# A change to a kernel

A Trainium2 kernel in raw Bass. Each change is traced through the code before it is run; then its result is given, and at the end why.

## The inputs

From the reference program:

~~~python
kernel_name = 'mk_hybrid_d2_jaxref_r8_e9b8e3'
~~~

The reference program's inputs, by name, type and shape:

~~~text
L0_attn_a_x: float32 [4, 1024, 128]
L0_attn_a_ln_gamma: float32 [128]
L0_attn_a_ln_beta: float32 [128]
L0_attn_a_W_up: float32 [128, 128]
L0_attn_a_b_up: float32 [128]
L0_attn_a_conv_w: float32 [64, 1, 3]
L0_attn_a_conv_b: float32 [64]
L0_attn_a_W_delta: float32 [64, 64]
L0_attn_a_b_delta: float32 [64]
L0_attn_a_W_B: float32 [64, 32]
L0_attn_a_W_C: float32 [64, 32]
L0_attn_a_A_log: float32 [64, 32]
L0_attn_a_D: float32 [64]
L0_attn_a_W_down: float32 [64, 128]
L0_attn_a_b_down: float32 [128]
L0_attn_b_W: float32 [128, 128]
L0_ffn_w_router: float32 [128]
L0_ffn_W_qkv: float32 [384, 128]
L0_ffn_W_out: float32 [128, 128]
L0_ffn_g1: float32 [128]
L0_ffn_g2: float32 [128]
L0_ffn_W1: float32 [341, 128]
L0_ffn_W2: float32 [341, 128]
L0_ffn_W3: float32 [128, 341]
L1_attn_a_WQ: float32 [128, 128]
L1_attn_a_WK: float32 [128, 128]
L1_attn_a_WV: float32 [128, 128]
L1_attn_a_WO: float32 [128, 128]
L1_attn_b_ln_g: float32 [128]
L1_attn_b_ln_b: float32 [128]
L1_attn_b_W_in: float32 [512, 128]
L1_attn_b_W_x: float32 [96, 256]
L1_attn_b_W_dt: float32 [256, 64]
L1_attn_b_b_dt: float32 [256]
L1_attn_b_W_out: float32 [128, 256]
L1_attn_b_conv_w: float32 [256, 1, 4]
L1_attn_b_conv_b: float32 [256]
L1_attn_b_A_log: float32 [256, 16]
L1_attn_b_D_param: float32 [256]
L1_attn_b_alpha: float32 [1]
L1_ffn_wqkv: float32 [2, 128, 1536]
L1_ffn_q_scale: float32 [2, 64]
L1_ffn_k_scale: float32 [2, 64]
L1_ffn_wo: float32 [2, 512, 128]
L1_ffn_ln_g: float32 [2, 128]
L1_ffn_ln_b: float32 [2, 128]
L1_ffn_w1: float32 [2, 128, 682]
L1_ffn_b1: float32 [2, 682]
L1_ffn_w2: float32 [2, 341, 128]
L1_ffn_b2: float32 [2, 128]
~~~

## The kernel

This version passes the check below. Parts that the changes do not touch are left out, as marked.

~~~python
from contextlib import ExitStack
import numpy as np
import concourse.bass as bass
from concourse import mybir
F32 = mybir.dt.float32
BF16 = mybir.dt.bfloat16
U32 = mybir.dt.uint32
ALU = mybir.AluOpType
ACT = mybir.ActivationFunctionType
AX_X = mybir.AxisListType.X
P = 128
D = 128
BATCH, SEQ = 4, 1024
TOK = BATCH * SEQ
TILES = TOK // P
TPB = SEQ // P
BANK = 512
MASKED = -1.0e30
STAGES = (1, 2, 3, 4, 5, 6, 7, 8)
class Count:
    def __init__(self, sem):
        self.sem, self.base = sem, 0
    def at(self, n):
        return self.base + n
# ... lines 25 to 28 left out
def layernorm(k, second_eps=None, pool_first=None, sp_first=None):
# ... lines 30 to 32 left out
    stats, moments, factor = (k.count(n) for n in ("ln_stats", "ln_moments", "ln_factor"))
    STEPS = 4 if second_eps is None else 9
    with ExitStack() as mem:
        def sb(name, shape):
            return mem.enter_context(nc.sbuf_tensor(k.name("ln_" + name), [P, TILES] + shape, F32))
        ST, MV = sb("stats", [6]), sb("moments", [2])
        VAR, RSTD, VAR2, RSTD2, LESS, SHIFT = (sb(n, []) for n in ("var", "rstd", "var2", "rstd2", "less", "shift"))
        block = mem.enter_context(nc.Block())
# ... lines 41 to 44 left out
        def of_act(t):
            return second_eps is None and t % 2 == 1
# ... lines 47 to 66 left out
        def _(sp):
            if sp_first:
                sp_first(sp)
        @block.scalar
        def _(act):
            for q in range(BATCH):
                act.wait_ge(factor.sem, factor.at(STEPS * (q + 1)))
                for t in tiles(q):
                    if second_eps is not None:
                        act.activation(k.ZZ[:, t, :], X[:, t, :], ACT.Identity, scale=RSTD2[:, t:t + 1], bias=SHIFT[:, t:t + 1])
                    elif of_act(t):
                        act.activation(k.Zpad[:, k.zindex(t), :], X[:, t, :], ACT.Identity, scale=RSTD[:, t:t + 1], bias=SHIFT[:, t:t + 1])
        @block.gpsimd
        def _(pool):
# ... lines 81 to 83 left out
            for q in range(BATCH):
# ... lines 85 to 90 left out
                if second_eps is not None:
# ... lines 92 to 96 left out
                    pool.tensor_scalar(row(VAR, q), row(VAR2, q), 1.0, second_eps, ALU.mult, ALU.add).then_inc(factor.sem, 1)
# ... lines 98 to 103 left out
                pool.tensor_tensor(row(SHIFT, q), row(LESS, q), row(RSTD if second_eps is None else RSTD2, q), ALU.mult).then_inc(factor.sem, 1)
# ... lines 105 to 107 left out
def scan(k, batches, halves_n, delta, du, parts, sel, a_col, fold, diag, u, out, gate, spare):
    nc = k.nc
    J, U = 16, 4
    LEAD = 5
    M = fold.shape[1]
    b_up, c_up, b_copied, decay_up, input_up, scanned, weighted, summed, y_taken = [
        k.count("scan_" + n) for n in ("b_up", "c_up", "b_copied", "decay_up", "input_up", "scanned", "weighted",
                                       "summed", "y_taken")]
    credited = (b_copied, input_up, scanned, weighted, summed, y_taken)
    for s in credited:
        s.passed(U)
    runs = [(b, hf) for b in range(batches) for hf in range(halves_n)]
    with ExitStack() as mem:
        ring = k.arena[4].rearrange("p (r s t) -> p r s t", r=2, t=SEQ)
        ring2 = k.arena6.rearrange("p (r s t) -> p r s t", r=3, t=SEQ)
# ... lines 123 to 127 left out
        block = mem.enter_context(nc.Block())
# ... lines 129 to 134 left out
        def steps(eng, body, begin=None):
            for o in range(len(runs)):
                if begin:
                    begin(o)
                with eng.Fori(0, J // U - 2) as jj:
                    for s in range(U):
                        body(o, jj * U + s, s)
                for j in range(J - 2 * U, J):
                    body(o, j, j % U)
        @block.sync
        def _(sp):
            for s in credited:
                sp.sem_inc(s.sem, U)
        @block.tensor
        def _(pe):
# ... lines 150 to 164 left out
            def body(o, j, s):
# ... lines 166 to 168 left out
                for c in range(2):
                    mm = pe.matmul(bank[6 + c][0:M, :], fold, weight[:, s % 2, c * BANK:(c + 1) * BANK], start=False,
# ... lines 171 to 180 left out
        def _(act):
# ... lines 182 to 186 left out
            def decay_of(o, j, s):
                b, hf = runs[o]
                act.wait_ge(scanned.sem, scanned.at(o * J + j - 1))
                act.activation(decay[:, s % 2], delta(b, hf), ACT.Exp, scale=a_col(hf, j)).then_inc(decay_up.sem, 1)
# ... lines 191 to 201 left out
        def _(pool):
            def body(o, j, s):
                i = o * J + j
                pool.wait_ge(b_copied.sem, b_copied.at(i + 1))
                pool.wait_ge(scanned.sem, scanned.at(i - 1))
                pool.tensor_tensor(inputs[:, s % 2], b_lane[:, s % 2], du(*runs[o]), ALU.mult).then_inc(input_up.sem, 1)
            steps(pool, body)
        @block.vector
        def _(dve):
            def scan_step(o, j, s):
# ... lines 212 to 214 left out
                dve.tensor_tensor_scan(state[s % U], decay[:, s % 2], inputs[:, s % 2], 0.0, ALU.mult, ALU.add).then_inc(
# ... lines 216 to 220 left out
            def body(o, j, s):
# ... lines 222 to 227 left out
                dve.tensor_tensor(weight[:, s % 2], state[s % U], two(2 + 2 * (s % 2)), ALU.mult).then_inc(weighted.sem, 1)
            scan_step(0, 0, 0)
            steps(dve, body, lambda o: take(o - 1) if o else None)
            take(len(runs) - 1)
    n = len(runs)
    for s in (b_up, c_up, b_copied, decay_up, input_up, scanned, weighted, summed):
        s.passed(n * J)
    y_taken.passed(n)
# ... lines 236 to 243 stand in the diff
    R = A[3][0:DI].rearrange("p (b t) -> p b t", b=BATCH)
    DELTA = A[1].rearrange("p (b t) -> p b t", b=BATCH)
    U = A[0].rearrange("p (b t) -> p b t", b=BATCH)
    DU = A[2].rearrange("p (b t) -> p b t", b=BATCH)
    TMP = A[4].rearrange("p (s t) -> p s t", t=SEQ)
    PARTS = A[5].bitcast(BF16).rearrange("p (m b t) -> p m b t", m=2, b=BATCH)
    NPART = 3 * NS
    bank, psum = k.bank, k.psum
    def two(first):
# ... lines 253 to 259 stand in the diff
                if b:
                    pe.wait_ge(normed.sem, normed.at(b))
                for j in range(TPB):
                    mm = pe.transpose(bank[j // 4][:, P * (j % 4):P * (j % 4 + 1)], k.ZZ[:, b * TPB + j, :], k.ident)
                mm.then_inc(turned.sem, 1)
                pe.wait_ge(normed.sem, normed.at(b + 1))
                if b:
                    pe.wait_ge(left.sem, left.at(b + 1))
                for c in range(2):
# ... lines 269 to 295 left out
        def _(act):
            for b in range(BATCH):
                act.wait_ge(right_up.sem, right_up.at(b + 1))
                act.activation(R[:, b, :], two(4)[0:DI, :], ACT.Silu, bias=w["b_right"]).then_inc(right.sem, 1)
                act.wait_ge(conv.sem, conv.at(KC * (b + 1)))
                act.activation(U[:, b, :], TMP[:, b % 2], ACT.Silu, bias=w["conv_b2"]).then_inc(u_up.sem, 1)
        @block.gpsimd
        def _(pool):
            bias = w["b_down_row"].unsqueeze(1).broadcast_to([P, TPB, D])
            for b in range(BATCH):
                pool.tensor_tensor(k.zpart(b), k.zpart(b), bias, ALU.add).then_inc(resid.sem, 1)
            for b in range(BATCH):
                pool.wait_ge(resid.sem, resid.at(b + 1))
                pool.tensor_tensor(k.xpart(b), k.xpart(b), k.zpart(b), ALU.add)
    names = ("d_up", "b_up", "c_up", "soft", "d_taken", "first", "rest", "mid", "parts", "delta")
# ... lines 311 to 316 stand in the diff
                if b:
                    pe.wait_ge(d_taken.sem, d_taken.at(b))
                    pe.wait_ge(soft.sem, soft.at(3 * b - 2))
                for c in range(2):
                    mm = pe.matmul(bank[c], w["delta2"], U[0:DI, b, c * BANK:(c + 1) * BANK], start=True, stop=True)
                mm.then_inc(d_up.sem, 1)
                for m in range(2):
                    if b:
                        pe.wait_ge(rest.sem, rest.at(2 * (b - 1) + m + 1))
                    for c in range(2):
                        mm = pe.matmul(bank[2 + 2 * m + c][0:NPART, :], w["bc3"][:, m, :], U[0:DI, b, c * BANK:(c + 1) * BANK],
# ... lines 328 to 330 left out
        def _(act):
            for b in range(BATCH):
# ... lines 333 to 338 left out
                act.activation(t, t, ACT.Exp, scale=-1.0).then_inc(soft.sem, 1)
                for m in range(2):
                    act.wait_ge(bc[m].sem, bc[m].at(b + 1))
                    act.activation(PARTS[0:NPART, m, b, :], two(2 + 2 * m)[0:NPART, :], ACT.Copy).then_inc(first.sem, 1)
                for m in range(2):
                    act.wait_ge(rest.sem, rest.at(2 * b + m + 1))
                    act.activation(PARTS[NS:2 * NS, m, b, :], TMP[NS:2 * NS, 2 + m, :], ACT.Copy)
                    act.activation(PARTS[2 * NS:NPART, m, b, :], TMP[2 * NS:NPART, 2 + m, :], ACT.Copy).then_inc(mid.sem, 1)
# ... lines 347 to 349 left out
        def _(dve):
            for b in range(BATCH):
                dve.wait_ge(soft.sem, soft.at(3 * b + 1))
                dve.tensor_scalar(DELTA[:, b, :], two(0), w["b_delta2"], 0.0, ALU.add, ALU.max).then_inc(d_taken.sem, 1)
                for m in range(2):
# ... lines 355 to 358 left out
                    dve.tensor_tensor(TMP[0:NPART, 2 + m, :], two(2 + 2 * m)[0:NPART, :], PARTS[0:NPART, m, b, :],
                                      ALU.subtract).then_inc(rest.sem, 1)
                for m in range(2):
                    dve.wait_ge(mid.sem, mid.at(2 * b + m + 1))
                    dve.tensor_tensor(PARTS[2 * NS:NPART, m, b, :], TMP[2 * NS:NPART, 2 + m, :],
                                      PARTS[2 * NS:NPART, m, b, :], ALU.subtract).then_inc(done.sem, 1)
                dve.wait_ge(d_taken.sem, d_taken.at(b + 1))
                dve.wait_ge(soft.sem, soft.at(3 * b + 3))
                dve.tensor_tensor(DELTA[:, b, :], DELTA[:, b, :], TMP[:, b % 2], ALU.add).then_inc(delta_up.sem, 1)
        @block.gpsimd
        def _(pool):
# ... lines 370 to 389 stand in the diff
    with nc.Block() as block:
        @block.tensor
        def _(pe):
            for b in range(len(batches)):
                if b >= 2:
                    pe.wait_ge(added.sem, added.at(b - 1))
                for j in range(TPB):
                    o = k.bank[2 * (b % 2) + j // 4][:, P * (j % 4):P * (j % 4 + 1)]
                    t = (b * TPB + j) * P
                    for n, (src, wt) in enumerate(zip(sources, weights)):
                        mm = pe.matmul(o, src[:, t:t + P], wt, start=n == 0, stop=n == len(sources) - 1)
                mm.then_inc(up.sem, 1)
        @block.vector
        def _(dve):
            for b, seq in enumerate(batches):
                x = k.X[:, seq * TPB:(seq + 1) * TPB, :]
                y = k.psum[:, 2 * (b % 2) * BANK:(2 * (b % 2) + 2) * BANK].rearrange("p (j d) -> p j d", d=D)
                dve.wait_ge(up.sem, up.at(b + 1))
                if scale is None:
                    dve.tensor_tensor(x, x, y, ALU.add).then_inc(added.sem, 1)
                else:
                    dve.scalar_tensor_tensor(out=x, in0=y, scalar=scale, in1=x, op0=ALU.mult,
                                             op1=ALU.add).then_inc(added.sem, 1)
    for s in (up, added):
        s.passed(len(batches))
def mamba_large(k):
    nc, w, bank, psum = k.nc, k.w, k.bank, k.psum
    HV, KC, NS = 2, 4, 16
    RANK, GAP = 64, 32
    NPART = 3 * GAP
    PAIR = 2
    layernorm(k, second_eps=1e-5)
    FT = k.Zpad.rearrange("p t d -> p (t d)")[:, 0:TOK]
    turned, normed, resid = k.count("m7_turned"), k.count("m7_normed"), k.count("m7_residual")
    with nc.Block() as block:
        @block.gpsimd
        def _(pool):
            for b in range(BATCH):
                pool.tensor_tensor(k.xpart(b), k.xpart(b), k.zpart(b), ALU.add).then_inc(resid.sem, 1)
        @block.tensor
        def _(pe):
            for b in range(BATCH):
                for j in range(TPB):
                    mm = pe.transpose(bank[2 * b + j // 4][:, P * (j % 4):P * (j % 4 + 1)], k.ZZ[:, b * TPB + j, :], k.ident)
                mm.then_inc(turned.sem, 1)
        @block.vector
        def _(dve):
            for b in range(BATCH):
                dve.wait_ge(turned.sem, turned.at(b + 1))
                dve.wait_ge(resid.sem, resid.at(BATCH))
                dve.tensor_scalar(FT[:, b * SEQ:(b + 1) * SEQ], psum[:, 2 * b * BANK:(2 * b + 2) * BANK], w["ln7_g"], w["ln7_b"],
                                  ALU.mult, ALU.add).then_inc(normed.sem, 1)
    def quad(a):
        return a.rearrange("p (h b t) -> p h b t", h=HV, b=PAIR)
    U, DELTA, DU, R = (quad(k.arena[n]) for n in (0, 1, 2, 3))
    LEFT = k.arena_wide[:, 0:HV * PAIR * (SEQ + KC - 1)].rearrange("p (h b t) -> p h b t", h=HV, b=PAIR)
    TMP = quad(k.arena[4])
    REST = k.arena6.rearrange("p (s t) -> p s t", t=SEQ)
    PARTS = k.arena[5].bitcast(BF16)[:, 0:2 * PAIR * SEQ].rearrange("p (m b t) -> p m b t", m=2, b=PAIR)
    def two(first):
        return psum[:, first * BANK:(first + 2) * BANK]
    with ExitStack() as mem:
        selt = mem.enter_context(nc.sbuf_tensor("m7_sel", [NPART, NS * P], BF16))
        loaded = k.count("m7_sel_in")
        with nc.Block() as block:
            @block.sync
            def _(sp):
                sp.dma_start(selt[:, :], k.dram["c_sel7"]).then_inc(loaded.sem, 16)
                sp.wait_ge(loaded.sem, loaded.at(16))
        for pair in range(BATCH // PAIR):
            channels(k, pair, two, FT, LEFT, U, R, TMP, HV, KC, PAIR)
            deltas(k, two, U, DELTA, DU, TMP, REST, PARTS, HV, PAIR, RANK, GAP, NPART)
            scan(k, PAIR, HV, lambda b, hf: DELTA[:, hf, b, :], lambda b, hf: DU[:, hf, b, :],
                 lambda m, b, c: PARTS[0:NPART, m, b, c * BANK:(c + 1) * BANK],
                 lambda j: selt[:, bass.ds(j * P, P)], lambda hf, j: w["A7"][:, hf, bass.ds(j, 1)], k.ident,
                 lambda hf: w["D7"][:, hf, :], lambda b, hf, c: U[:, hf, b, c * BANK:(c + 1) * BANK],
                 lambda b, hf: R[:, hf, b, :], lambda b, hf: R[:, hf, b, :],
                 [k.arena[5][:, n * SEQ:(n + 1) * SEQ] for n in (2, 3)])
            project_back(k, [R[:, hf].rearrange("p b t -> p (b t)") for hf in range(HV)],
                         [w["w7_outT"][:, hf, :] for hf in range(HV)], range(pair * PAIR, (pair + 1) * PAIR), w["alpha"])
def channels(k, pair, two, FT, LEFT, U, R, TMP, HV, KC, PAIR):
    nc, w, bank = k.nc, k.w, k.bank
    left_up, right_up, left, right, conv = cs = [k.count("m7c_" + n) for n in ("left_up", "right_up", "left", "right", "conv")]
    with nc.Block() as block:
        @block.tensor
        def _(pe):
            for b in range(PAIR):
                for q in range(2 * HV):
                    n = b * HV + q % HV
                    if b:
                        done = left if q < HV else right
                        pe.wait_ge(done.sem, done.at((1 if q < HV else 0) + n - HV + 1))
                    for c in range(2):
                        at = (pair * PAIR + b) * SEQ + c * BANK
                        mm = pe.matmul(bank[2 * q + c], w["w7_inT"][:, q * P:(q + 1) * P], FT[:, at:at + BANK], start=True, stop=True)
                    mm.then_inc((left_up if q < HV else right_up).sem, 1)
        @block.vector
        def _(dve):
            dve.memset(LEFT[:, :, :, 0:KC - 1], 0.0).then_inc(left.sem, 1)
            for b in range(PAIR):
                for hf in range(HV):
                    n = b * HV + hf
                    dve.wait_ge(left_up.sem, left_up.at(n + 1))
                    dve.tensor_copy(LEFT[:, hf, b, KC - 1:], two(2 * hf)).then_inc(left.sem, 1)
                    dve.wait_ge(left.sem, left.at(n + 2))
                    acc, taps = TMP[:, hf, b, :], w["conv7_w"][:, hf, :]
                    dve.tensor_scalar(acc, LEFT[:, hf, b, 0:SEQ], taps[:, 0:1], None, ALU.mult).then_inc(conv.sem, 1)
                    for tap in range(1, KC):
                        dve.wait_ge(conv.sem, conv.at(KC * n + tap))
                        dve.scalar_tensor_tensor(out=acc, in0=LEFT[:, hf, b, tap:tap + SEQ], scalar=taps[:, tap:tap + 1],
                                                 in1=acc, op0=ALU.mult, op1=ALU.add).then_inc(conv.sem, 1)
        @block.scalar
        def _(act):
            for b in range(PAIR):
                for hf in range(HV):
                    act.wait_ge(right_up.sem, right_up.at(b * HV + hf + 1))
                    act.activation(R[:, hf, b, :], two(4 + 2 * hf), ACT.Silu).then_inc(right.sem, 1)
                for hf in range(HV):
                    act.wait_ge(conv.sem, conv.at(KC * (b * HV + hf + 1)))
                    act.activation(U[:, hf, b, :], TMP[:, hf, b, :], ACT.Silu, bias=w["conv7_b"][:, hf:hf + 1])
# ... lines 510 to 513 left out
def deltas(k, two, U, DELTA, DU, TMP, REST, PARTS, HV, PAIR, RANK, GAP, NPART):
    nc, w, bank = k.nc, k.w, k.bank
    names = ("t_up", "dt", "d_up", "b_up", "c_up", "size", "decay", "log", "d_taken", "first", "rest", "mid", "parts", "delta")
    t_up, dt_in, d_up, b_up, c_up, size, decay, log, d_taken, first, rest, mid, done, delta_up = [k.count("m7d_" + n) for n in names]
    bc = (b_up, c_up)
    DT = REST[0:RANK, 2:2 + PAIR, :]
    with nc.Block() as block:
        @block.tensor
        def _(pe):
            def part(b, m):
                if b:
                    pe.wait_ge(rest.sem, rest.at(2 * (b - 1) + m + 1))
                for c in range(2):
                    for hf in range(HV):
                        mm = pe.matmul(bank[2 + 2 * m + c][0:NPART, :], w["bc7"][:, m, hf, :],
                                       U[:, hf, b, c * BANK:(c + 1) * BANK], start=hf == 0, stop=hf == HV - 1)
                mm.then_inc(bc[m].sem, 1)
            for b in range(PAIR):
# ... lines 532 to 534 left out
                for c in range(2):
                    for hf in range(HV):
                        mm = pe.matmul(bank[c][0:RANK, :], w["w7_dtin"][:, hf, :], U[:, hf, b, c * BANK:(c + 1) * BANK],
# ... lines 538 to 551 left out
        def _(act):
            def first_part(b, m):
                act.wait_ge(bc[m].sem, bc[m].at(b + 1))
                act.activation(PARTS[0:NPART, m, b, :], two(2 + 2 * m)[0:NPART, :], ACT.Copy).then_inc(first.sem, 1)
            def second_part(b, m):
                act.wait_ge(rest.sem, rest.at(2 * b + m + 1))
                act.activation(PARTS[GAP:2 * GAP, m, b, :], REST[GAP:2 * GAP, m, :], ACT.Copy)
                act.activation(PARTS[2 * GAP:NPART, m, b, :], REST[2 * GAP:NPART, m, :], ACT.Copy).then_inc(mid.sem, 1)
            for b in range(PAIR):
# ... lines 561 to 564 left out
                for hf in range(HV):
                    act.wait_ge(size.sem, size.at(HV * b + hf + 1))
                    act.activation(TMP[:, hf, b, :], TMP[:, hf, b, :], ACT.Exp, scale=-1.0).then_inc(decay.sem, 1)
# ... lines 568 to 574 left out
        def _(dve):
# ... lines 576 to 578 left out
            def leave(b, m):
# ... lines 580 to 583 left out
                dve.tensor_tensor(REST[0:NPART, m, :], two(2 + 2 * m)[0:NPART, :], PARTS[0:NPART, m, b, :],
                                  ALU.subtract).then_inc(rest.sem, 1)
            def third_part(b, m):
                dve.wait_ge(mid.sem, mid.at(2 * b + m + 1))
                dve.tensor_tensor(PARTS[2 * GAP:NPART, m, b, :], REST[2 * GAP:NPART, m, :],
                                  PARTS[2 * GAP:NPART, m, b, :], ALU.subtract).then_inc(done.sem, 1)
            take_dt(0)
            for b in range(PAIR):
                leave(b, 0)
                for hf in range(HV):
                    n = HV * b + hf
                    dve.wait_ge(size.sem, size.at(n + 1))
                    dve.tensor_scalar(DELTA[:, hf, b, :], two(6 * hf), w["b7_dt"][:, hf:hf + 1], 0.0, ALU.add,
# ... lines 597 to 601 left out
                for hf in range(HV):
# ... lines 603 to 605 left out
                    dve.tensor_tensor(DELTA[:, hf, b, :], DELTA[:, hf, b, :], TMP[:, hf, b, :], ALU.add).then_inc(delta_up.sem, 1)
                third_part(b, 1)
        @block.gpsimd
        def _(pool):
            for b in range(PAIR):
                for hf in range(HV):
                    pool.wait_ge(delta_up.sem, delta_up.at(HV * b + hf + 1))
                    pool.tensor_tensor(DU[:, hf, b, :], DELTA[:, hf, b, :], U[:, hf, b, :], ALU.mult)
# ... lines 614 to 626 left out
def turn_stream(k, into, stride, lead):
    nc, bank = k.nc, k.bank
    turned, taken = k.count("turned"), k.count("turned_taken")
    with nc.Block() as block:
        @block.tensor
        def _(pe):
            for b in range(BATCH):
                for j in range(TPB):
                    mm = pe.transpose(bank[2 * b + j // 4][:, P * (j % 4):P * (j % 4 + 1)], k.Zpad[:, k.zindex(b * TPB + j), :], k.ident)
                mm.then_inc(turned.sem, 1)
        def take(eng, copy, b):
            eng.wait_ge(turned.sem, turned.at(b + 1))
            copy(into[:, b * stride + lead:b * stride + lead + SEQ], k.psum[:, 2 * b * BANK:(2 * b + 2) * BANK])
        @block.vector
        def _(dve):
            for b in range(0, BATCH, 2):
                take(dve, dve.tensor_copy, b)
        @block.scalar
        def _(act):
            for b in range(1, BATCH, 2):
                take(act, act.copy, b)
    turned.passed(BATCH)
def band_attention(k):
    nc, w, bank = k.nc, k.w, k.bank
    WIN, KEYS = 64, 256
    layernorm(k)
# ... lines 653 to 655 left out
    qw, q_up, scores, peak, probs, pt, pts, o_up, inverse, relu, added, cleared, resid = [k.count("band_" + n) for n in names]
    credited = (q_up, pts, relu, added, pt, o_up, inverse)
    with ExitStack() as mem:
        def sb(name, shape, dt=F32):
            return mem.enter_context(nc.sbuf_tensor("band_" + name, shape, dt))
        mask = sb("mask", [P, TPB, KEYS], BF16)
        PR, PT, Q, RO = (k.arena[3][:, at:at + 2 * n].rearrange("p (s t) -> p s t", s=2)
                         for at, n in ((0, 3 * P), (6 * P, 3 * P), (12 * P, P), (14 * P, D)))
        low, total, inv = (sb(n, [P, 2]) for n in ("low", "total", "inv"))
        with nc.Block() as block:
            @block.sync
            def _(sp):
                sp.dma_start(mask[:, :, :], k.dram["c_band"].rearrange("p (j c) -> p j c", j=TPB)).then_inc(cleared.sem, 16)
                for s in credited:
                    sp.sem_inc(s.sem, 2)
                sp.wait_ge(cleared.sem, cleared.at(16))
            @block.gpsimd
            def _(pool):
                pool.memset(PR, 0.0)
                pool.memset(ZT, 0.0)
# ... lines 676 to 687 left out
        with nc.Block() as block:
            @block.tensor
            def _(pe):
                def column(i):
                    return i * P + (i // TPB) * (2 * WIN)
                def query(i, s):
                    pe.wait_ge(q_up.sem, q_up.at(i - 1))
                    pe.matmul(bank[s][:, 0:P], w["W_band"], ZT[:, bass.ds(column(i) + WIN, P)], start=True,
                              stop=True).then_inc(qw.sem, 1)
                def score(i, s):
                    pe.wait_ge(q_up.sem, q_up.at(i + 1))
                    pe.matmul(bank[2 + s][:, 0:KEYS], Q[:, s, :], ZT[:, bass.ds(column(i), KEYS)], start=True, stop=False)
# ... lines 700 to 776 left out
            def _(pool):
                for b in range(BATCH):
                    add = pool.tensor_tensor(k.xpart(b), k.xpart(b), k.zpart(b), ALU.add)
                add.then_inc(resid.sem, 1)
def causal_attention(k):
    nc, w, bank = k.nc, k.w, k.bank
    HEADS, HD, STRIP = 16, 8, 32
    GROUPS, IN, PARTS = 4, 4, 3
    ROUNDS, SLOTS = BATCH * GROUPS, 4
# ... lines 786 to 790 left out
    PT = k.big[:, SLOTS * GROUP:(SLOTS + 2) * GROUP].rearrange("p (s h t) -> p s h t", s=2, h=IN)
# ... lines 792 to 802 left out
    layernorm(k, pool_first=clear)
# ... lines 804 to 810 left out
    loaded = [k.count(f"causal_loaded{s}") for s in range(SLOTS)]
    peaks_in = [k.count(f"causal_peaks_in{s}") for s in range(SLOTS)]
    with ExitStack() as mem:
        def sb(name, shape, dt=F32):
            return mem.enter_context(nc.sbuf_tensor("causal_" + name, shape, dt))
# ... lines 816 to 825 left out
        def load_round(sp, r, s):
            for m in range(2):
# ... lines 828 to 830 left out
                for a in range(PARTS):
                    for c in range(PARTS):
                        rows = slice((a * PARTS + c) * HD, (a * PARTS + c + 1) * HD)
                        sp.dma_start(QK[rows, s, m, :].rearrange("e (h t) -> e h t", h=IN), of_round[:, :, a if m else c, :]).then_inc(loaded[s].sem, 16)
        CH = [(c, m) for c in range(TOK // BANK) for m in range(2)]
        with nc.Block() as block:
            @block.sync
            def _(sp):
                for m in range(2):
                    sp.dma_start(mask[:, m, :], k.dram["c_causal"] if m == 0 else k.dram["c_causal_turned"]).then_inc(cleared.sem, 16)
                sp.dma_start(sums, k.dram["c_sums"]).then_inc(cleared.sem, 16)
                sp.wait_ge(vs_in.sem, vs_in.at(1))
                for hh in range(IN):
                    sp.dma_start(WS[STRIP * hh:STRIP * hh + HD, :, :],
                                 k.dram["L1_attn_a_WO"].rearrange("(g h e) d -> h e g d", g=GROUPS, h=IN)[hh]).then_inc(cleared.sem, 16)
                for s in range(SLOTS - 1):
                    sp.dma_start(QK[PEAK:PEAK + PARTS, s, 1, :], k.dram["c_ones"]).then_inc(cleared.sem, 16)
# ... lines 848 to 881 left out
            def _(pe):
                pe.wait_ge(vs_in.sem, vs_in.at(2))
                for i, (c, m) in enumerate(CH):
                    if i >= 4:
                        pe.wait_ge(left.sem, left.at(i - 3))
                    pe.matmul(bank[i % 4], WP[:, m, :], FT[:, c * BANK:(c + 1) * BANK], start=True, stop=True).then_inc(qk_up.sem, 1)
                    if m:
                        if c >= 4:
                            pe.wait_ge(v_in.sem, v_in.at(c - 3))
                        for j in range(4):
                            mm = pe.matmul(bank[4 + c % 4][:, j * P:(j + 1) * P], FT[:, c * BANK + j * P:c * BANK + (j + 1) * P], w["WV"],
                                           start=True, stop=True)
                        mm.then_inc(v_up.sem, 1)
            @block.scalar
            def _(act):
                def part_two(i):
                    c, m = CH[i]
                    act.wait_ge(left.sem, left.at(i + 1))
                    act.copy(parts[c // 2 % 2][:, m, 1, (c % 2) * BANK:][:, 0:BANK], REST[:, i % 2, :]).then_inc(second.sem, 1)
                for i, (c, m) in enumerate(CH):
                    act.wait_ge(qk_up.sem, qk_up.at(i + 1))
                    if c >= 4 and c % 2 == 0:
                        act.wait_ge(written[m][c // 2 - 2].sem, written[m][c // 2 - 2].at(16))
                    act.copy(parts[c // 2 % 2][:, m, 0, (c % 2) * BANK:][:, 0:BANK], bank[i % 4]).then_inc(first.sem, 1)
                    if i:
                        part_two(i - 1)
                part_two(len(CH) - 1)
            @block.vector
            def _(dve):
                for i, (c, m) in enumerate(CH):
                    dve.wait_ge(first.sem, first.at(i + 1))
                    if i >= 2:
                        dve.wait_ge(third.sem, third.at(i - 1))
                    dve.tensor_tensor(REST[:, i % 2, :], bank[i % 4], parts[c // 2 % 2][:, m, 0, (c % 2) * BANK:][:, 0:BANK],
                                      ALU.subtract).then_inc(left.sem, 1)
                    if m:
                        dve.wait_ge(v_up.sem, v_up.at(c + 1))
                        dve.tensor_copy(V.rearrange("p (b g) j c -> p b j g c", b=BATCH)[:, c // 2, 4 * (c % 2):4 * (c % 2) + 4, :, :],
                                        bank[4 + c % 4].rearrange("p (j g c) -> p j g c", j=4, g=GROUPS)).then_inc(v_in.sem, 1)
# ... lines 921 to 928 left out
        second_units, after = [], {}
# ... lines 930 to 957 left out
        for i, (_, heads, size) in enumerate(second_units):
# ... lines 959 to 971 left out
        with nc.Block() as block:
            @block.sync
            def _(sp):
# ... lines 975 to 992 left out
                def body(r, s, before, more, b, g):
# ... lines 994 to 997 left out
                    if not before:
                        sp.wait_ge(fed.sem, fed.at(1))
                        sp.dma_start(QK[PEAK:PEAK + PARTS, 3, 1, :], k.dram["c_ones"]).then_inc(loaded[3].sem, 16)
# ... lines 1001 to 1007 left out
            def _(pool):
                def split_maxima(r, n, s, count):
                    pool.wait_ge(s1_free.sem, s1_free.at(n + 1))
                    if count is not None:
                        pool.wait_ge(*count)
# ... lines 1013 to 1029 left out
                def body(r, s, before, more, b, g):
# ... lines 1031 to 1033 left out
                    if before and (not isinstance(r, int) or r + 3 < ROUNDS):
# ... lines 1035 to 1037 left out
                        pool.memset(QK[PEAK:PEAK + PARTS, (s + 3) % SLOTS, 0, :], 0.0).then_inc(zeroed.sem, 1)
# ... lines 1039 to 1041 left out
                    if more:
                        turn = b + 1 + (1 if s == 0 and before else 0)
                        split_maxima(r + 1, start + steps.index(("turn", 0)), s, (peaks_in[s].sem, peaks_in[s].at(turn * 16 * PARTS)))
                rounds(pool, body)
            @block.tensor
            def _(pe):
# ... lines 1048 to 1112 left out
                def feed(r, s, fill):
                    pe.wait_ge(loaded[s].sem, loaded[s].at(16 * (fill * 2 * PARTS * PARTS + (s == 3))))
# ... lines 1115 to 1122 left out
                def body(r, s, before, more, b, g):
# ... lines 1124 to 1126 left out
                    pe.wait_ge(peaks_in[s].sem, peaks_in[s].at(fill * 16 * PARTS))
# ... lines 1128 to 1148 left out
            def _(act):
# ... lines 1150 to 1154 left out
                def body(r, s, before, more, b, g):
                    for i, (kt, heads, size) in enumerate(second_units):
# ... lines 1157 to 1160 left out
                        if size > BANK:
                            place, into = k.psum[:, base + kt * P:base + 2 * BANK], PT[:, kt % 2, heads[0], kt * P:SEQ]
                        else:
                            stride = 2 * BANK // len(heads) if size > P else P
                            place = k.psum[:, base:base + len(heads) * stride].rearrange("p (h t) -> p h t", t=stride)[:, :, stride - size:]
                            into = PT[:, kt % 2, heads[0]:heads[0] + len(heads), kt * P:SEQ]
                        act.activation(into, place, ACT.Exp, scale=SCALE).then_inc(probs.sem, 1)
# ... lines 1168 to 1212 left out
    layernorm(k, sp_first=lambda sp: local_tables(k, sp))
# ... lines 1214 to 1218 left out
        def _(dve):
            for b in range(0, BATCH, 2):
                dve.tensor_tensor(k.xpart(b), k.xpart(b), k.zpart(b), ALU.add)
        @block.gpsimd
        def _(pool):
            for b in range(1, BATCH, 2):
                pool.tensor_tensor(k.xpart(b), k.xpart(b), k.zpart(b), ALU.add)
def local_tables(k, sp):
    d, loaded = k.dram, k.count("local_tables")
# ... lines 1228 to 1230 left out
    sp.dma_start(base, d["c_rope"].rearrange("p (j a m d) -> p j a m d", j=TPB, a=2, m=2)).then_inc(loaded.sem, 16)
    sp.dma_start(mask, d["c_local"].rearrange("p (m c) -> p m c", m=2)).then_inc(loaded.sem, 16)
    for depth in range(2):
        for m, name in enumerate(("q_scale", "k_scale")):
            row = d["L1_ffn_" + name][depth]
            sp.dma_start(scales[depth][:, 0, m, :], row.partition_broadcast(P)).then_inc(loaded.sem, 16)
            sp.dma_start(scales[depth][:, 1, m, 0:half], row[half:HD].partition_broadcast(P)).then_inc(loaded.sem, 16)
            sp.dma_start(scales[depth][:, 1, m, half:HD], row[0:half].partition_broadcast(P)).then_inc(loaded.sem, 16)
    sp.wait_ge(loaded.sem, loaded.at(16 * 14))
# ... lines 1240 to 1244 left out
def local_attention(k, depth):
# ... lines 1246 to 1249 left out
    A = k.arena
# ... lines 1251 to 1273 left out
    PT = cut(5, 0, 0, (HEADS, 2, P))
# ... lines 1275 to 1283 left out
        def _(sp):
            for s in credited:
                sp.sem_inc(s.sem, CREDIT)
        @block.vector
        def _(dve):
            scales = SC.rearrange("p m a d -> p (m a) d")
            for j in range(TPB):
                dve.tensor_tensor(TABLE[:, j].rearrange("p m a d -> p (m a) d"), BASE[:, j].rearrange("p m a d -> p (m a) d"),
                                  scales, ALU.mult)
            if depth == 0:
                dve.memset(KT[:, 0, :, 0:WIN], 0.0)
                dve.memset(k.Zpad[:, 0:TILES + BATCH + 1:TPB + 1, :], 0.0)
        @block.gpsimd
        def _(pool):
            if depth == 0:
                pool.memset(PR[:, :, :, 0:WIN], 0.0)
                pool.memset(QT, 0.0)
                pool.memset(V[:, RING - 1, :], 0.0)
# ... lines 1302 to 1316 left out
    with nc.Block() as block:
# ... lines 1318 to 1545 left out
        def _(pool):
            def fetch(i, s):
# ... lines 1548 to 1550 left out
                pool.tensor_copy(ZS[:, s, :], flat[:, bass.ds(k.zindex(i) * D - 64, KEYS)]).then_inc(zs_in.sem, 1)
# ... lines 1552 to 1582 left out
def load_layer(k, sp, depth, loaded):
# ... lines 1584 to 1600 left out
    for into, source in pairs:
        sp.dma_start(into, source).then_inc(loaded.sem, 16)
def gated_units(k, depth):
# ... lines 1604 to 1610 left out
    A = k.arena
# ... lines 1612 to 1637 left out
        def _(sp):
            for s in credited:
                sp.sem_inc(s.sem, CREDIT)
# ... lines 1641 to 1745 left out
        def _(pool):
            with pool.Fori(0, UNITS // 2) as v:
                for s in range(2):
                    u = v * 2 + s
                    pool.wait_ge(moments.sem, moments.at(u + 1))
                    pool.sem_inc(held.sem, 1)
                    pool.tensor_scalar(VAR[:, s, :], MV[:, s, :, 1], 1.0, EPS, ALU.mult, ALU.add).then_inc(rstd.sem, 1)
                    pool.wait_ge(rstd.sem, rstd.at(2 * u + 1))
                    pool.tensor_tensor(RSTD[:, s, :], VAR[:, s, :], k.minus_half[:, 0:UNIT], ALU.pow).then_inc(rstd.sem, 1)
# ... lines 1755 to 1759 left out
def routed_ffn(k):
# ... lines 1761 to 1770 left out
    A = k.arena
    layernorm(k)
# ... lines 1773 to 1780 left out
    PT = A[5][0:CAP, :].rearrange("p (b c r) -> p b c r", b=BATCH, c=HEADS // 2)
    at = [0]
    def place(*shape):
        n = int(np.prod(shape))
        names = "abcd"[:len(shape)]
        flat = k.arena6[:, at[0]:at[0] + n]
# ... lines 1787 to 1799 left out
    names = ("loaded", "resid", "routed", "score", "rank", "idx", "idx_up", "idxT", "hotr", "hott_up", "hott", "picked", "xs", "ss",
             "rs", "h", "h_up", "ht", "qk_up", "qk", "v_up", "v", "qb", "s_up", "soft", "exp", "e", "pt_up", "pt", "pv", "o", "ot_up",
             "ot", "xa_up", "xa", "up", "sil", "prod", "down", "y", "spread", "added")
    c = {n: k.count("route_" + n) for n in names}
    def inc(ins, name):
        return ins.then_inc(c[name].sem, 16 if name == "loaded" else 1)
# ... lines 1806 to 1808 left out
    with nc.Block() as block:
        @block.sync
        def _(sp):
            d = k.dram
            sp.dma_start(IOTA, d["c_iota"].partition_broadcast(P)).then_inc(c["loaded"].sem, 16)
            sp.dma_start(MASK, d["c_ranks"]).then_inc(c["loaded"].sem, 16)
            sp.dma_start(HEADMASK, d["c_heads"]).then_inc(c["loaded"].sem, 16)
            wait(sp, "loaded", 48)
        @block.gpsimd
        def _(pool):
            for b in range(BATCH):
                inc(pool.tensor_tensor(k.xpart(b), k.xpart(b), k.zpart(b), ALU.add), "resid")
            for n in range(2):
                wait(pool, "ss", T * (n + 1))
                inc(pool.tensor_scalar(MS[:, n, :], SS[:, n, :], 1.0 / D, EPS, ALU.mult, ALU.add), "rs")
                wait(pool, "rs", 2 * n + 1)
                inc(pool.tensor_tensor(RS[:, n, :], MS[:, n, :], k.minus_half[:, 0:T], ALU.pow), "rs")
# ... lines 1826 to 1909 left out
        def _(act):
# ... lines 1911 to 1924 left out
            for b in range(BATCH):
                wait(act, "soft", 2 * b + 2)
                e = E[:, b].rearrange("p c t -> p (c t)")
                inc(act.activation(e, e, ACT.Exp, scale=SCALE), "exp")
# ... lines 1929 to 1941 left out
        def _(dve):
            wait(dve, "score", 1)
            wait(dve, "loaded", 48)
# ... lines 1945 to 2016 left out
    for n, total in (("loaded", 48), ("resid", BATCH), ("routed", 1), ("score", 1), ("rank", 3 * CAP // TOP), ("idx", 2 + 2 * BATCH),
# ... lines 2018 to 2024 left out
def load(k):
    nc, d, w = k.nc, k.dram, k.w
    loads = []
    def keep(name, shape, *pairs, dt=F32):
        t = k.mem.enter_context(nc.sbuf_tensor("w_" + name, list(shape), dt))
        w[name] = t[tuple(slice(None) for _ in shape)]
        for into, source in pairs:
            loads.append((w[name] if into is None else t[into], source))
# ... lines 2033 to 2037 left out
    x = k.dram["L0_attn_a_x"].rearrange("b s d -> (b s) d").rearrange("(t p) d -> p t d", p=P)
    for b in range(BATCH):
        loads.append((k.X[:, b * TPB:(b + 1) * TPB, :], x[:, b * TPB:(b + 1) * TPB, :]))
# ... lines 2041 to 2056 left out
    keep("bc3", (64, 2, 96), *[((slice(None), m, slice(32 * r, 32 * r + 32)), d[a + n]) for m, n in enumerate(("W_B", "W_C"))
                               for r in range(3)])
    al = d[a + "A_log"].rearrange("d (n j) -> n d j", n=2)
    keep("A1", (P, 16), ((slice(0, 64),), al[0]), ((slice(64, 128),), al[1]))
    keep("D1col", (64, 1), (None, col(d[a + "D"])))
    keep("D1", (P, 64))
    keep("fold", (P, 64), (None, d["c_fold"]))
    keep("W_down", (64, P), (None, d[a + "W_down"]))
# ... lines 2065 to 2070 stand in the diff
    loaded = k.count("loaded")
    with nc.Block() as block:
        @block.sync
        def _(sp):
            for into, source in loads[:FIRST]:
                sp.dma_start(into, source).then_inc(loaded.sem, 16)
            sp.wait_ge(loaded.sem, loaded.at(16 * FIRST))
        @block.vector
        def _(dve):
# ... lines 2080 to 2119 stand in the diff
    stored = k.count("stored")
    out = k.out.rearrange("b s d -> (b s) d").rearrange("(t p) d -> p t d", p=P)
    with k.nc.Block() as block:
        @block.sync
        def _(sp):
            for b in range(BATCH):
                part = slice(b * TPB, (b + 1) * TPB)
                sp.dma_start(out[:, part, :], k.X[:, part, :]).then_inc(stored.sem, 16)
            sp.wait_ge(stored.sem, 16 * BATCH)
def halves(n, size):
    return [(i, min(size, n - i)) for i in range(0, n, size)]
def keep_later(k, keep, loads, col):
    d, w = k.dram, k.w
    k.turn = turn = []
    natural = k.arena[1]
    at = [0]
    def turned(source, *pairs):
        r, c = source.shape
        place = natural[0:r, at[0]:at[0] + c]
        at[0] += c
        loads.append((place, source))
        turn.append((place, pairs or None))
        return len(turn) - 1
    def into(n, *pairs):
        turn[n] = (turn[n][0], pairs)
    full = slice(None)
    if {2, 4} & set(STAGES):
        f = "L0_ffn_"
        keep("qkvT", (P, 3 * D))
        for i, r in halves(3 * D, P):
            into(turned(d[f + "W_qkv"][i:i + r, :]), (w["qkvT"][:, i:i + r], full))
        keep("f_outT", (P, D))
        into(turned(d[f + "W_out"]), (w["f_outT"], full))
        DFF = d[f + "W1"].shape[0]
        keep("f_upT", (P, 2, DFF))
        for m, name in enumerate(("W1", "W2")):
            for i, r in halves(DFF, P):
                into(turned(d[f + name][i:i + r, :]), (w["f_upT"][:, m, i:i + r], full))
        keep("f_downT", (P, 3, D))
        for n, (i, r) in enumerate(halves(DFF, P)):
            into(turned(d[f + "W3"][:, i:i + r]), (w["f_downT"][0:r, n, :], full))
# ... lines 2161 to 2164 left out
    if 3 in STAGES:
        keep("W_band", (P, P), (None, d["L0_attn_b_W"]))
    if 5 in STAGES:
        for n in "QKVO":
            keep("W" + n, (P, P), (None, d["L1_attn_a_W" + n]))
    if 7 in STAGES:
        f = "L1_attn_b_"
        keep("w7_inT", (P, 4 * P))
        for i, r in halves(4 * P, P):
            into(turned(d[f + "W_in"][i:i + r, :]), (w["w7_inT"][:, i:i + r], full))
# ... lines 2175 to 2177 left out
        for hf in range(2):
            into(turned(d[f + "W_x"][:, hf * P:(hf + 1) * P]), (w["w7_dtin"][:, hf, :], slice(0, 64)),
                 *[(w["bc7"][:, m, hf, 32 * r:32 * r + 16], slice(64 + 16 * m, 80 + 16 * m)) for m in range(2) for r in range(3)])
            into(turned(d[f + "W_out"][:, hf * P:(hf + 1) * P]), (w["w7_outT"][:, hf, :], full))
        keep("w7_dtT", (64, 2 * P))
        for i, r in halves(2 * P, P):
            into(turned(d[f + "W_dt"][i:i + r, :]), (w["w7_dtT"][:, i:i + r], full))
# ... lines 2185 to 2191 left out
        keep("A7", (P, 2, 16), (None, d[f + "A_log"].rearrange("(h p) n -> p h n", h=2)))
# ... lines 2193 to 2195 left out
    if {6, 8} & set(STAGES):
        HID = d["L1_ffn_w2"].shape[1]
        k.layers = [{}, {}]
        k.layers_in = Count(k.mem.enter_context(k.nc.semaphore("layers_in")))
# ... lines 2200 to 2206 left out
def turn_weights(k):
    nc, w = k.nc, k.w
    up, out, clear = k.count("turn_up"), k.count("turn_out"), k.count("turn_clear")
    if not k.turn:
        return
    with nc.Block() as block:
        @block.tensor
        def _(pe):
            for n, (place, _) in enumerate(k.turn):
                r, c = place.shape
                if n >= 8:
                    pe.wait_ge(out.sem, out.at(n - 7))
                pe.transpose(k.bank[n % 8][0:c, 0:r], place, k.ident[0:r, 0:r]).then_inc(up.sem, 1)
# ... lines 2220 to 2279 left out
def build(nc, dram, out):
    k = Core()
    k.nc, k.dram, k.out, k.w = nc, dram, out, {}
    counts, free = {}, []
    with ExitStack() as mem:
        k.mem = mem
        def count(name):
            if name not in counts:
                sem = free.pop() if free else mem.enter_context(nc.semaphore(name))
                counts[name] = Count(sem)
            return counts[name]
        def end_stage():
            with nc.Block() as block:
                @block.sync
                def _(sp):
                    for c in counts.values():
                        sp.sem_clear(c.sem)
# ... lines 2297 to 2302 left out
        k.count, k.name = count, name
        X = mem.enter_context(nc.sbuf_tensor("X", [P, TILES, D], F32))
        Zpad = mem.enter_context(nc.sbuf_tensor("Z", [P, TILES + BATCH + 1, D], F32))
        k.X, k.Zpad = X, Zpad[:, :, :]
        k.zindex = lambda i: i + i // TPB + 1
        k.zpart = lambda b: k.Zpad[:, b * (TPB + 1) + 1:(b + 1) * (TPB + 1), :]
        k.xpart = lambda b: k.X[:, b * TPB:(b + 1) * TPB, :]
        big = mem.enter_context(nc.sbuf_tensor("arena", [P, 6 * TOK + 16], F32))
        k.big = big
        k.arena = [big[:, (i * TOK + (16 if i > 2 else 0)):][:, 0:TOK] for i in range(6)]
        k.arena_wide = big[:, 2 * TOK:3 * TOK + 16]
        k.arena6 = mem.enter_context(nc.sbuf_tensor("arena6", [P, 6 * SEQ], F32))[:, :]
        k.ZZ = k.arena[0].rearrange("p (t d) -> p t d", d=D)
        psum = mem.enter_context(nc.psum_tensor("psum", [P, 8 * BANK], F32))
# ... lines 2317 to 2321 left out
        for s in STAGES:
# ... lines 2323 to 2327 left out
def constants():
# ... lines 2329 to 2336 left out
    c["c_sel1"] = bf16((row[:, None, None] == lane[None]).reshape(96, 16 * P))
    more_constants(c, f32, bf16, eye)
    return c
def kernel(**inputs):
# ... lines 2341 to 2345 left out
    arrays, dram = {}, {}
    for source in (inputs, constants()):
        for name, value in source.items():
            a = _np.ascontiguousarray(value)
            arrays["in_" + name] = a
            dram[name] = nc.dram_tensor("in_" + name, a.shape, _mybir.dt.from_np(a.dtype), kind="ExternalInput").ap()
            if a.dtype == _np.uint16:
                dram[name] = dram[name].bitcast(_mybir.dt.bfloat16)
    out = nc.dram_tensor("out_x", (BATCH, SEQ, D), _mybir.dt.float32, kind="ExternalOutput").ap()
    build(nc, dram, out)
    r = _run(nc, [arrays], core_ids=[0])
    return r.results[0]["out_x"]
~~~

## The check

Each version is built for the chip and then run in the instruction-level simulator with its race detector on. The run must end, and the outputs must be finite and agree with the reference within bounds. A version can fail by a data race, a semaphore race, a deadlock, NaN or inf, wrong values, a read of memory that it has not written, or a refusal by the build. The simulator fills memory that was never written with NaN and refuses most reads of bytes that still belong to an earlier tile. The race detector takes semaphore waits and drains, with what follows from them, as order. Queue order serves between TensorE's matmuls and transposes, except in the row-tile case below; on another engine it does not order a compute instruction's write after an earlier compute instruction's read, whatever the distance. It also counts as data races, when nothing orders them, two engines on one PSUM bank and 32-partition quadrant, reads included; two matmuls from different row tiles of one tiling mode into one bank and quadrant; and two Pool instructions in which different Q7 cores both read or both write the same 16 partitions, the cores being counted from each operand's start partition. A wait on an engine's compute instruction covers its earlier compute instructions. Most reads of SBUF or PSUM bytes last written under another tensor's name are refused, padding included.

## Change 1, to the kernel above

~~~diff
--- before.py
+++ after.py
@@ -236,8 +236,8 @@
 def mamba_small(k):
     nc, w = k.nc, k.w
     DI, NS, KC = 64, 32, 3
-    layernorm(k, second_eps=1e-5, sp_first=k.load_rest)
-    loaded_weights(k)
+    layernorm(k, second_eps=1e-5, sp_first=k.load_first)
+    first_weights(k)
     A = k.arena
     FT = A[1]
     LEFT = k.arena_wide[:, 0:BATCH * (SEQ + KC - 1)].rearrange("p (b t) -> p b t", b=BATCH)
@@ -253,7 +253,15 @@
         return psum[:, first * BANK:(first + 2) * BANK]
     names = ("turned", "normed", "left_up", "right_up", "left", "right", "conv", "u", "residual")
     turned, normed, left_up, right_up, left, right, conv, u_up, resid = cs = [k.count("m1_" + n) for n in names]
+    mem = ExitStack()
+    selt = mem.enter_context(nc.sbuf_tensor("m1_sel", [NPART, 16 * P], BF16))
+    loaded, later = k.count("m1_sel_in"), k.count("later")
     with nc.Block() as block:
+        @block.sync
+        def _(sp):
+            sp.dma_start(selt[:, :], k.dram["c_sel1"]).then_inc(loaded.sem, 16)
+            k.load_later(sp, later)
+            sp.wait_ge(loaded.sem, loaded.at(16))
         @block.tensor
         def _(pe):
             for b in range(BATCH):
@@ -311,6 +319,9 @@
     d_up, b_up, c_up, soft, d_taken, first, rest, mid, done, delta_up = [k.count("m1p_" + n) for n in names]
     bc = (b_up, c_up)
     with nc.Block() as block:
+        @block.sync
+        def _(sp):
+            sp.wait_ge(later.sem, later.at(k.later_loads))
         @block.tensor
         def _(pe):
             for b in range(BATCH):
@@ -370,20 +381,14 @@
             for b in range(BATCH):
                 pool.wait_ge(delta_up.sem, delta_up.at(b + 1))
                 pool.tensor_tensor(DU[:, b, :], DELTA[:, b, :], U[:, b, :], ALU.mult)
-    with ExitStack() as mem:
-        selt = mem.enter_context(nc.sbuf_tensor("m1_sel", [NPART, 16 * P], BF16))
-        loaded = k.count("m1_sel_in")
-        with nc.Block() as block:
-            @block.sync
-            def _(sp):
-                sp.dma_start(selt[:, :], k.dram["c_sel1"]).then_inc(loaded.sem, 16)
-                sp.wait_ge(loaded.sem, loaded.at(16))
-        scan(k, BATCH, 1, lambda b, hf: DELTA[:, b, :], lambda b, hf: DU[:, b, :],
-             lambda m, b, c: PARTS[0:NPART, m, b, c * BANK:(c + 1) * BANK],
-             lambda j: selt[:, bass.ds(j * P, P)], lambda hf, j: w["A1"][:, bass.ds(j, 1)], w["fold"], lambda hf: w["D1"],
-             lambda b, hf, c: U[:, b, c * BANK:(c + 1) * BANK], lambda b, hf: R[:, b, :], lambda b, hf: R[:, b, :],
-             [k.zpart(b).rearrange("p j d -> p (j d)") for b in range(2)])
+    scan(k, BATCH, 1, lambda b, hf: DELTA[:, b, :], lambda b, hf: DU[:, b, :],
+         lambda m, b, c: PARTS[0:NPART, m, b, c * BANK:(c + 1) * BANK],
+         lambda j: selt[:, bass.ds(j * P, P)], lambda hf, j: w["A1"][:, bass.ds(j, 1)], w["fold"], lambda hf: w["D1"],
+         lambda b, hf, c: U[:, b, c * BANK:(c + 1) * BANK], lambda b, hf: R[:, b, :], lambda b, hf: R[:, b, :],
+         [k.zpart(b).rearrange("p j d -> p (j d)") for b in range(2)])
+    mem.close()
     project_back(k, [R.rearrange("p b t -> p (b t)")], [w["W_down"]])
+    later_weights(k)
 def project_back(k, sources, weights, batches=range(BATCH), scale=None):
     nc = k.nc
     up, added = k.count("back_up"), k.count("back_added")
@@ -2065,6 +2070,7 @@
     keep("b_down_row", (P, P), (None, d[a + "b_down"].partition_broadcast(P)))
     keep("minus_half", (P, TILES))
     k.minus_half = w["minus_half"]
+    LATER = len(loads)
     keep_later(k, keep, loads, col)
     FIRST = BATCH + 1
     assert loads[FIRST - 1][0] is w["ident"]
@@ -2080,40 +2086,52 @@
             dve.memset(w["minus_half"], -0.5)
             dve.memset(k.Zpad[:, 0:TILES + BATCH + 1:TPB + 1, :], 0.0)
     loaded.passed(16 * FIRST)
-    def load_rest(sp):
-        for into, source in loads[FIRST:]:
+    def load_first(sp):
+        for into, source in loads[FIRST:LATER]:
             sp.dma_start(into, source).then_inc(loaded.sem, 16)
+        sp.wait_ge(loaded.sem, loaded.at(16 * (LATER - FIRST)))
+    def load_later(sp, later):
+        for into, source in loads[LATER:]:
+            sp.dma_start(into, source).then_inc(later.sem, 16)
         if {6, 8} & set(STAGES):
             for depth in range(2):
                 load_layer(k, sp, depth, k.layers_in)
-        sp.wait_ge(loaded.sem, loaded.at(16 * len(loads[FIRST:])))
-    if 1 in STAGES:
-        k.load_rest = load_rest
-    else:
+    k.load_first, k.load_later, k.later_loads = load_first, load_later, 16 * (len(loads) - LATER)
+    if 1 not in STAGES:
+        later = k.count("later")
         with nc.Block() as block:
             @block.sync
             def _(sp):
-                load_rest(sp)
-        loaded_weights(k)
-def loaded_weights(k):
+                load_first(sp)
+                load_later(sp, later)
+                sp.wait_ge(later.sem, later.at(k.later_loads))
+        later_weights(k)
+def first_weights(k):
     nc, w = k.nc, k.w
     a_exp = k.count("a_exp")
     with nc.Block() as block:
         @block.scalar
         def _(act):
             act.activation(w["A1"], w["A1"], ACT.Exp).then_inc(a_exp.sem, 1)
-            if 7 in STAGES:
-                act.activation(w["A7"], w["A7"], ACT.Exp).then_inc(a_exp.sem, 1)
         @block.vector
         def _(dve):
             dve.memset(w["D1"][64:P, :], 0.0)
             dve.tensor_scalar(w["D1"][0:64, :], k.ident[0:64, 0:64], w["D1col"], None, ALU.mult)
             dve.wait_ge(a_exp.sem, a_exp.at(1))
             dve.tensor_scalar(w["A1"], w["A1"], -1.0, None, ALU.mult)
-            if 7 in STAGES:
+def later_weights(k):
+    nc, w = k.nc, k.w
+    if 7 in STAGES:
+        a_exp = k.count("a7_exp")
+        with nc.Block() as block:
+            @block.scalar
+            def _(act):
+                act.activation(w["A7"], w["A7"], ACT.Exp).then_inc(a_exp.sem, 1)
+            @block.vector
+            def _(dve):
                 for hf in range(2):
                     dve.tensor_scalar(w["D7"][:, hf, :], k.ident, w["D7col"][:, hf:hf + 1], None, ALU.mult)
-                dve.wait_ge(a_exp.sem, a_exp.at(2))
+                dve.wait_ge(a_exp.sem, a_exp.at(1))
                 dve.tensor_scalar(w["A7"], w["A7"], -1.0, None, ALU.mult)
     turn_weights(k)
 def store(k):
~~~

### Trace

1. The hunks, in order.
 - `mamba_small` head: `layernorm(... sp_first=k.load_first)` and `first_weights(k)` replace `k.load_rest` and `loaded_weights(k)`.
 - Names of the m1 block: `mem = ExitStack()`, the tensor `m1_sel` [96, 2048] BF16, counts `m1_sel_in` and `later`. A sync program issues the `c_sel1` DMA, then `k.load_later(sp, later)`, then waits for `loaded` only.
 - m1p block: a sync program waits for `later`.
 - Scan: `m1_sel` is no longer allocated and loaded here. `mem.close()` follows the scan and `later_weights(k)` follows `project_back`.
 - `load`: `LATER = len(loads)` is taken before `keep_later`. `load_first` takes `loads[FIRST:LATER]`, `load_later` takes `loads[LATER:]` plus `load_layer`.
 - Weights: the A1/D1 work stays in `first_weights`. The A7/D7 work and `turn_weights(k)` move to `later_weights`.

2. Does `load_first` fetch all that stage 1 needs? A1, D1col, fold, W_down, bc3 and b_down_row are kept before `LATER`, at lines printed above it. `loaded.passed(16 * FIRST)` moves the base, and `sp.wait_ge(loaded.sem, loaded.at(16 * (LATER - FIRST)))` matches one increment of 16 per DMA. `first_weights` comes after the layernorm block, so its reads of A1 and D1col follow that wait. That closes.

3. Semaphore names. In the m1 code `loaded` is `k.count("m1_sel_in")`, while `load_later` uses its argument `later`, so the two streams have separate semaphores. `sp.wait_ge(loaded.sem, loaded.at(16))` has one DMA behind it, and 16 is its full count. `later.at(k.later_loads)` is 16 times `len(loads) - LATER`, which is the number of DMAs in the loop. The layer DMAs count on `layers_in`. No count mismatch here.

4. Is `m1_sel` safe to allocate early? It takes 16·128·2 = 4096 bytes per partition, and the same tensor stood beside the scan's tensors before. It is written by DMA in the m1 block, after the layernorm tensors were released at the end of an earlier block. The scan's own `ExitStack` nests inside and closes before `mem.close()`. Its DMA is waited for before the scan reads it. That closes.

5. `first_weights`: the activation on A1 increments `a_exp` to 1, and the Vector engine waits `a_exp.at(1)` before multiplying by -1. In `later_weights` the count is a separate one, `a7_exp`, with one increment and a wait for 1. A7 and D7col are loaded in the later part, and the sync wait in the m1p block ends before that. That also closes.

6. Where do the later loads land? In `keep_later`, `natural = k.arena[1]`, and `turned` gives `place = natural[0:r, at[0]:at[0] + c]` with `loads.append((place, source))`. This function is not touched by the diff, and it is called after `LATER = len(loads)`, so every such entry is in `loads[LATER:]`. With stages 2 and 4 in `STAGES`, the first entries are three pieces of `W_qkv`: rows 0:128, 128:256, 256:384. `w["qkvT"]` has 128 partitions, so each source piece has 128 columns. They land at `arena[1][0:128, 0:128]`, `[.., 128:256]` and `[.., 256:384]`. `W_out` and the W1/W2/W3 pieces follow, then stage 7's W_in and W_x pieces.

7. Who else uses `arena[1]` while these DMAs are in flight? Question: is the region idle from the m1 block until `turn_weights`? In `mamba_small`, `A = k.arena`, `FT = A[1]` and `DELTA = A[1].rearrange("p (b t) -> p b t", b=BATCH)`. FT is the transposed activation of this block. Its writing and reading lines fall in the left-out lines 269 to 295, so the FT conflict is not fully printed, though `normed` and the alias show its purpose. DELTA is printed in full.

8. Run the m1p block at b = 0. The Vector program waits `soft.at(1)`, then does `dve.tensor_scalar(DELTA[:, b, :], two(0), ...)`, writing `arena[1]` columns 0:1024 on all 128 partitions. The sync program of the same block does only `sp.wait_ge(later.sem, later.at(k.later_loads))`. No other engine of this block waits for `later`, and the sync program increments nothing. The m1 block's sync waits `m1_sel_in` only, and the `c_sel1` DMA is issued before those of `load_later`, so that wait says nothing about the other DMAs. Thus the DMA of `W_qkv[0:128]` into columns 0:128 and the write of `DELTA[:, 0, 0:128]` touch the same bytes with nothing between them.

9. Does a block's end order it? If the m1 block ended with a barrier on all engines, it would cover issued instructions. For DMA completion, as the Trainium skill's DMA page states, the ordering a kernel author has is the completion semaphore. `later` is not waited for until the m1p sync program, which runs beside the DELTA writes. In the earlier version `load_rest` waited for all in the layernorm block and `turn_weights` read `arena[1]` before FT was written. That order is gone.

10. Further trips. b = 1 writes columns 1024:2048, b = 3 writes 3072:4096. The last printed touches are `dve.tensor_tensor(DELTA[:, b, :], DELTA[:, b, :], TMP[:, b % 2], ALU.add)` and Pool's read of DELTA for DU, which are equally unordered with the DMAs into the first columns.

11. The consequence for values. `later_weights` calls `turn_weights` after the scan, where `pe.transpose(k.bank[n % 8][0:c, 0:r], place, ...)` reads `place`. By then DELTA has overwritten all 4096 columns if the DMAs landed early, so `qkvT` would be a transpose of DELTA. If they landed late, DELTA itself is damaged. Either way the values are wrong, but the outputs are compared only at the end of the run.

12. Remaining places, briefly. `load_layer`'s destinations are left out, so nothing is claimed for them. `w7_*` and A7 destinations are kept tensors of their own, first used after `later_weights`. The branch with `1 not in STAGES` is not taken.

13. Weighing: the certain fault met first is the unordered overlap in `arena[1]` between the DMAs of `load_later` and stage 1's use of the region as FT and DELTA. It holds on every schedule, since no wait lies between them. Wrong weights come after it. The forecast is a data race reported in stage 1.

Verdict before the run: it fails with a data race (chance of passing: 3 in 100).

### Result

The version failed with a data race.

~~~text
RaceCondition: Single-core race (core 0)
WRITE(arena) without proper synchronization with prior op WRITE(arena) that updates later to 16, but this WRITE only waited on later >= 0. The prior op is SDMA packets on HWDGE queue of SP (qSPDynamicHW) engines 0,1,2,3,4,5,6,7,8,9,10,11,12,13,14,15 (#35 on engine 0).
Prior Instruction I-364 :  SP DMACopy out=[dt.float32@arena_set+4096:[[24592, 128], [1, 128]]] in=[dt.float32@in_L0_ffn_W_qkv_set:[[128, 128], [1, 128]]] queue=qSPDynamicHW mode=Copy oob_is_err=True cce_op=AluOpType.bypass single_packet=False ant_dge_precooked=True  update:S[later]+=16
Current Instruction I-504 : DVE TensorScalarPtr wait:S[m1_turned]>=1 out=[dt.float32@arena_set+4096:[[24592, 128], [1, 1024]]] in=[dt.float32@psum_set:[[4096, 128], [1, 1024]], dt.float32@w_ln_gamma_set:[[1, 128], [1, 1]], dt.float32@w_ln_beta_set:[[1, 128], [1, 1]]] op0=AluOpType.mult reverse0=False op1=AluOpType.add reverse1=False apply_transpose=False is_tensor_scalar_addr=False is_scalar_tensor_tensor=False is_tensor_tensor_scan=False negate_second_output=False  update:S[m1_normed]++1
~~~

## Trying a fix

Steps 6 to 9 and 13 found this. I-364 is the `W_qkv` piece landing in `arena[1]`, offset 4096; I-504 is the FT write of columns 0:1024, unordered with `later`. Only the turned pieces must wait until DELTA is dead, so they are issued beside `project_back`.

~~~diff
--- before.py
+++ after.py
@@ -388,10 +388,15 @@
          [k.zpart(b).rearrange("p j d -> p (j d)") for b in range(2)])
     mem.close()
-    project_back(k, [R.rearrange("p b t -> p (b t)")], [w["W_down"]])
+    project_back(k, [R.rearrange("p b t -> p (b t)")], [w["W_down"]],
+                 sp_first=lambda sp: k.load_turned(sp, k.count("turn_in")))
     later_weights(k)
-def project_back(k, sources, weights, batches=range(BATCH), scale=None):
+def project_back(k, sources, weights, batches=range(BATCH), scale=None, sp_first=None):
     nc = k.nc
     up, added = k.count("back_up"), k.count("back_added")
     with nc.Block() as block:
+        if sp_first:
+            @block.sync
+            def _(sp):
+                sp_first(sp)
         @block.tensor
         def _(pe):
@@ -2097,4 +2102,9 @@
             for depth in range(2):
                 load_layer(k, sp, depth, k.layers_in)
+    def load_turned(sp, arrived):
+        for into, source in k.turn_loads:
+            sp.dma_start(into, source).then_inc(arrived.sem, 16)
+        sp.wait_ge(arrived.sem, arrived.at(16 * len(k.turn_loads)))
+    k.load_turned = load_turned
     k.load_first, k.load_later, k.later_loads = load_first, load_later, 16 * (len(loads) - LATER)
     if 1 not in STAGES:
@@ -2106,4 +2116,5 @@
                 load_later(sp, later)
                 sp.wait_ge(later.sem, later.at(k.later_loads))
+                load_turned(sp, k.count("turn_in"))
         later_weights(k)
 def first_weights(k):
@@ -2150,4 +2161,5 @@
     d, w = k.dram, k.w
     k.turn = turn = []
+    k.turn_loads = []
     natural = k.arena[1]
     at = [0]
@@ -2156,5 +2168,5 @@
         place = natural[0:r, at[0]:at[0] + c]
         at[0] += c
-        loads.append((place, source))
+        k.turn_loads.append((place, source))
         turn.append((place, pairs or None))
         return len(turn) - 1
~~~

The scan is the last user of DELTA, and `project_back` reads only R, weights, PSUM and X, so `arena[1]` is free for the turned pieces. Their full count is awaited before that block ends and `turn_weights` reads them. The count of `later` shrinks with its list, and no SBUF is added, only one semaphore. The remaining risk is a left-out destination or a load list used elsewhere. Chance of passing: 86 in 100.

The patched version passed the check.

The run confirms that the patch cures the fault: the turned pieces enter `arena[1]` once DELTA is dead. It was not run on a chip. It gives up their overlap with the m1 and m1p blocks; only `project_back` now covers them. Change 1 gave them no overlap with the scan, since the m1p block's sync program waited for `later`. "must wait until DELTA is dead" holds only while the staging stays in `arena[1]`. The branch for `1 not in STAGES` was edited too, and no run took it.

## Why change 1 failed

The deciding rule is in the message and in the Trainium skill's DMA page, where the ordering a kernel author has is the completion semaphore. Before the change, `load_rest` waited during the layernorm for every DMA in `loads[FIRST:]`, and `turn_weights` read the staged pieces before FT was written; the layer DMAs counted on `layers_in`.

The trace in hindsight. The forecast was right. Steps 6 to 9 decided it: staging in `arena[1]`, the aliases FT and DELTA, and no wait on `later` in the m1 block. Recounted: three `W_qkv` pieces of 128 by 128, and DELTA covering 4 × 1024 = 4096 columns, both hold.

Step 12 is false: "`w7_*` and A7 destinations are kept tensors of their own, first used after `later_weights`". The loads for the turned `w7_*` weights go to `natural`, as step 6 itself says, and A7 is first used inside `later_weights` by its Exp.

Step 10 is false in calling the DELTA add and Pool's read the last printed touches: `scan` reads DELTA through `delta(b, hf)` in the Exp of `decay_of`, after the m1p wait on `later`. Step 9 says that `load_rest` waited for all; its wait counted only the DMAs in `loads[FIRST:]`, not the layer DMAs.

Step 7 left FT's write to unprinted lines and followed DELTA; the message names the FT write, which comes earlier. The wrong values of step 11 were not run.

To carry over. When loads are deferred so that they overlap a stage, list the destination of each deferred DMA, staging areas included, and check every alias of that memory from the issue to the wait on its semaphore, and on to the last read of the staged data.
